# A change to a kernel

A Trainium2 kernel in raw Bass. Each change is traced through the code before it is run; then its result is given, and at the end why.

## The inputs

The reference program's inputs, by name, type and shape:

~~~text
x: float32 [3125, 64]
src: int32 [100000]
dst: int32 [100000]
edge_attr_128: float32 [100000, 128]
edge_attr_64: float32 [100000, 64]
edge_type_32: int32 [100000]
L0_gnn_relation_weight: float32 [32, 64, 64]
L0_gnn_res_w1: float32 [64, 64]
L0_gnn_res_w2: float32 [64, 64]
L2_gnn_W_f: float32 [256, 64]
L2_gnn_b_f: float32 [64]
L2_gnn_W_s: float32 [256, 64]
L2_gnn_b_s: float32 [64]
L3_gnn_W1l: float32 [64, 320]
L3_gnn_b1l: float32 [320]
L3_gnn_W1r: float32 [64, 320]
L3_gnn_b1r: float32 [320]
L3_gnn_att1: float32 [5, 64]
L3_gnn_bias1: float32 [64]
L3_gnn_W2l: float32 [64, 320]
L3_gnn_b2l: float32 [320]
L3_gnn_W2r: float32 [64, 320]
L3_gnn_b2r: float32 [320]
L3_gnn_att2: float32 [5, 64]
L3_gnn_bias2: float32 [64]
L3_gnn_Wfc: float32 [64, 64]
L3_gnn_bfc: float32 [64]
~~~

## The kernel

This version passes the check below. Parts that the changes do not touch are left out, as marked.

~~~python
from contextlib import ExitStack, contextmanager
import concourse.bass as bass
from concourse import mybir
P = 128
N, D = 3125, 64
E = 100000
R = 32
H = 5
HD = H * D
DE = 128
NB = N // 125
NR = P * NB
J = 784
EP = P * J
# ... lines 15 to 17 left out
K = 28
NCH = J // K
CE = 128
CH = EP // CE
# ... lines 22 to 26 left out
S = NT * TS
SP = 95
SQ = S // SP
assert S >= CH + N // WD + 1 and SP * SQ == S and NB % WD == 0
EG = 4
CW = P * EG
NC = EP // CW
WN = NB
NWIN = N // WN
WC = WN * H
LP, LQ = 108, 3
LS = LP * LQ
U = 6
FP = 16
assert LS >= NC + NWIN + 1 and LS % (2 * U) == 0 and NC % 2 == 0
WR = 42
ZC = D + 2
ZH = H * ZC
TR = ZH + D
KC = 12
# ... lines 47 to 50 left out
CR, CQ = 112, J // 112
PN, BP = 4, 8
# ... lines 53 to 61 left out
class Chain:
    def __init__(self, eng, sem):
        self.eng, self.sem, self.n, self.turn = eng, sem, 0, None
    def count(self):
        return self.n if self.turn is None else self.turn + self.n
    def mark(self, ins):
        self.n += 1
        ins.then_inc(self.sem, 1)
        return self.count()
    def wait(self, at=None):
        self.eng.wait_ge(self.sem, self.count() if at is None else at)
    def link(self, ins):
        self.mark(ins)
        self.wait()
    def begin(self, i, each):
        self.before, self.each, self.turn = self.n, each, i * each
    def end(self, turns):
        assert self.n - self.before == self.each, (self.n - self.before, self.each)
        self.n = self.before + self.each * turns
        self.turn = None
class Space:
# ... lines 83 to 85 left out
    def sb(self, name, shape, dt=f32):
        return self.ctx.enter_context(self.nc.sbuf_tensor(self.own(name), shape, dt))
    def ps(self, name, shape, dt=f32):
        return self.ctx.enter_context(self.nc.psum_tensor(self.own(name), shape, dt))
    def sem(self, name):
        self.sems.append(self.ctx.enter_context(self.nc.semaphore(self.own(name))))
        return self.sems[-1]
# ... lines 93 to 110 left out
def setup(nc, g, a):
# ... lines 112 to 120 left out
    g.idxEnd, g.idxCar = g.sb("idxEnd", [P, NB], i32), g.sb("idxCar", [P, NB], i32)
    g.idxStart, g.row0 = g.sb("idxStart", [P, NB], i32), g.sb("row0", [P, 1], i32)
    with phase(nc) as s:
# ... lines 124 to 131 left out
        cleared = s.sem("cleared")
# ... lines 133 to 206 left out
def first_tables(nc, g, a):
# ... lines 208 to 211 left out
    PT = NP // CR
    with phase(nc) as t:
# ... lines 214 to 224 left out
        last, last_i = t.sb("last", [CR, CQ]), t.sb("last_i", [CR, CQ], i32)
# ... lines 226 to 234 left out
        first_i, first = t.sb("first_i", [CH // 7, 7], i32), t.sb("first", [CH // 7, 7])
        ones, iotaI = t.sb("ones", [P, P]), t.sb("iotaI", [P, P], i32)
        diag = t.sb("diag", [CH // 7, 7, CH // 7])
        win, begin = t.sb("win", [P, CH]), t.sb("begin", [P, CH])
# ... lines 239 to 241 left out
        before = t.sb("before", [P, max(SQ, PT) + 1, CH], bf16)
# ... lines 243 to 252 left out
        with nc.Block() as block:
# ... lines 254 to 310 left out
            def _(pe):
                for b in range(NB):
# ... lines 313 to 317 left out
                    for h in range(2):
                        if b >= 1:
                            pe.wait_ge(half_out[h], b)
                        for q in range(2):
                            end = pe.matmul(psH[:, h, q * 512:(q + 1) * 512], xT[:, b % 2, :],
                                            w[:, (2 * h + q) * 512:(2 * h + q + 1) * 512], start=True, stop=True)
                        end.then_inc(half_made[h], 1)
                    if b == 1:
                        pe.wait_ge(wide, 1)
                        for q in range(7):
                            at = (q % 4) * (CH // 7)
                            end = pe.matmul(psX[:, q // 4, at:at + CH // 7], ones[0:CH // 7, :], diag[:, q, :],
# ... lines 330 to 333 left out
                for q in range(CQ):
                    end = pe.transpose(psX[:, q // 4, (q % 4) * CR:(q % 4 + 1) * CR], hps[:, q, :], g.ident[0:CR, 0:CR])
# ... lines 336 to 463 left out
class Tiles:
    GS = 4
    NG = (TS + GS - 1) // GS
# ... lines 467 to 470 left out
        self.hot = s.sb("hot", [P, 2, 2 * TS, P], bf16)
        self.tile = s.sb("tile", [P, 2, NB, TC], bf16)
        self.ps, self.iota = s.ps("psA", [P, self.RING, 512]), s.ps("ps_iota", [P, P])
# ... lines 474 to 478 left out
        at = bass.ds(tile * TS, TS) if not isinstance(tile, int) else slice(tile * TS, (tile + 1) * TS)
# ... lines 480 to 514 left out
        at = bass.ds(before * P, P) if not isinstance(before, int) else slice(before * P, (before + 1) * P)
# ... lines 516 to 519 left out
def relation_rows(nc, g, a):
    M = NP // BP // NCH
    PC, W = M * BP, BP * CE
# ... lines 523 to 525 left out
    with phase(nc) as s:
        stage, rows = s.sb("stage_i", [P, 2, K], i32), s.sb("rows_s", [P, 2, K, 2 * D])
        locs, near = s.sb("pair_loc", [P, 2, PC * CE], bf16), s.sb("near", [P, 2, W], bf16)
        hot, window = s.sb("pair_hot", [P, 2, W]), s.sb("window", [P, 2, BP, D])
# ... lines 530 to 533 left out
        two = lambda name: [s.sem(f"{name}{k}") for k in range(2)]
        locs_in, window_in, run_out, t_out, x_out = (two(n) for n in ("locs_in", "window_in", "run_out", "t_out", "x_out"))
        dve_c, copied, staged, numbered, laned, told = (
            s.sem(n) for n in ("dve_c", "copied", "staged", "numbered", "laned", "told"))
# ... lines 538 to 541 left out
        with nc.Block() as block:
# ... lines 543 to 552 left out
                def turn(i, first, last):
                    for k in range(2):
                        x = i * 2 + k
                        base = nc.values_load_multi_w_load_instructions(
                            g.pair_base[0:1, bass.ds(x * M, M)], engines=[mybir.EngineType.SP], min_val=0, max_val=NR // PN - BP,
                            skip_runtime_bounds_check_because="bounded where the table is made")[1]
                        for m in range(M):
                            n = k * M + m
                            sp.wait_ge(paired, batch(i, n) + 1)
                            sp.dma_start(window[:, n % 2], blocks[:, bass.ds(base[m], BP), 0:D]).then_inc(window_in[n % 2], 16)
                            if m == 2:
                                if not (last and k == 1):
                                    sp.wait_ge(hot_ready, x * M + 1)
                                    load_locs(x + 1, 1 - k)
                                if not (first and k == 0):
                                    tiles.store(sp, i * TB + (2 * k - 1), 1)
                            if m == 4 and not (first and k == 0):
                                store_runs(x - 1, 1 - k)
                            if m == 6:
                                tiles.store(sp, i * TB + 2 * k, 0)
# ... lines 573 to 595 left out
            def _(pe):
                tiles.pe_begin(pe)
                pe.sem_inc(paired, 2)
                with pe.Fori(0, NCH // 2) as i:
                    for n in range(2 * M):
# ... lines 601 to 612 left out
                        for at in (2 * m, 2 * m + 1):
                            r, part = 2 * k + at // Tiles.NG, at % Tiles.NG
# ... lines 615 to 618 left out
            def _(act):
# ... lines 620 to 632 left out
                def turn(i, last):
                    for n in range(2 * M):
                        k, m = divmod(n, M)
                        if n + 1 < 2 * M:
                            pair_hots(i, n + 1)
                        elif not last:
                            pair_hots(i + 1, 0)
                        for at in (2 * m, 2 * m + 1):
                            r, part = 2 * k + at // Tiles.NG, at % Tiles.NG
                            tiles.move(act, i * TB + r, r, part, i * (TB // 2) + r // 2)
                        if m == M - 1:
                            x = i * 2 + k
                            act.wait_ge(got[k], i * (16 * K) + 16 * K)
                            act.dma_start(g.t_rows.rearrange("p (j c) -> p j c", c=D)[:, bass.ds(x * K, K), :],
                                          rows[:, k, :, 0:D]).then_inc(t_out[k], 16)
                            act.dma_start(g.x_src.rearrange("(j p) c -> p j c", p=P)[:, bass.ds(x * K, K), :],
                                          rows[:, k, :, D:2 * D]).then_inc(x_out[k], 16)
# ... lines 650 to 659 left out
            def _(v):
# ... lines 661 to 680 left out
                before = c.n
# ... lines 682 to 694 left out
def relation_scores(nc, g):
    B, HK = 4, K // 2
    TURNS = NCH // B
    with phase(nc) as s:
# ... lines 699 to 708 left out
        hot, counted = ([s.sem(f"{n}{k}") for k in range(2)] for n in ("hot", "counted"))
        made, dve, degrees, total, before, sq, sqd = (
# ... lines 711 to 722 left out
        with nc.Block() as block:
# ... lines 724 to 752 left out
                def turn(i, last):
                    for k in range(B):
                        x = i * B + k
                        act.wait_ge(summed, x + (B + 1))
                        act.activation(ef[:, k], ef[:, k], ACT.Tanh).then_inc(tanh, 1)
                        if not last:
                            load_dst(act, mybir.EngineType.Activation, x + B, k, HK)
# ... lines 760 to 765 left out
            def _(v):
# ... lines 767 to 785 left out
                def add(i, k):
                    v.wait_ge(ef_in[k], i * 16 + 16)
                    v.wait_ge(z_in[k], i * (16 * K) + 16 * K)
                    v.tensor_tensor(ef[:, k], ef[:, k], dst_z[:, k], ALU.add).then_inc(summed, 1)
# ... lines 790 to 798 left out
                def turn(i, last):
                    for k in range(B):
                        if k + 1 < B:
                            add(i, k + 1)
                        elif not last:
                            add(i + 1, 0)
                        count(i, k)
                        reduce(i, k)
# ... lines 807 to 816 left out
                for h in range(2):
                    v.wait_ge(turned, h + 1)
                    lo, hi = (0, 4) if h == 0 else (4, CQ)
                    end = v.tensor_copy(rows[:, lo:hi, :], psS[0:CR, h, 0:(hi - lo) * CE].rearrange("r (q e) -> r q e", e=CE))
                end.then_inc(moved, 1)
                deg, cum, tot, start, has = (w[:, n, :] for n in range(5))
                t1, q, cross, end, t2 = (w[:, n, :] for n in range(5, 10))
# ... lines 824 to 858 left out
            def _(pe):
# ... lines 860 to 873 left out
                for q in range(CQ):
                    end = pe.transpose(psS[0:CR, q // 4, (q % 4) * CE:(q % 4 + 1) * CE], sj[:, q * CR:(q + 1) * CR], g.ident[:, :])
# ... lines 876 to 880 left out
def carry_over(nc, g, s, heads, first, last, out, combine):
# ... lines 882 to 885 left out
    ps = s.ps("ps_carry", [P, 2, P])
    pt = s.ps("ps_carried", [P, 2, D])
    ready, turned, scanned, back, chain = (s.sem(f"carry_{n}") for n in ("ready", "turned", "scanned", "back", "chain"))
# ... lines 889 to 973 left out
def scan_columns(v, out, data, prev, cont, first, last):
    for f in range(first, last):
        end = v.tensor_tensor_scan(out[:, :, f], cont, data[:, :, f], prev[:, f:f + 1], ALU.mult, ALU.add)
# ... lines 977 to 983 left out
        self.scanned, self.ready = s.sem("scanned"), s.sem("ready")
# ... lines 985 to 1006 left out
    def turn(self, act, i, k):
        act.wait_ge(self.scanned, i * 2 + k + 3)
        act.wait_ge(self.free[k], i + 1)
        act.activation(self.run[:, k], self.sums[:, k].rearrange("p c j -> p j c"), ACT.Copy).then_inc(self.ready, 1)
# ... lines 1011 to 1022 left out
def weighted_sums(nc, g):
    with phase(nc) as s:
# ... lines 1025 to 1028 left out
        dve_c, weighted, relaid, firsts = s.sem("dve_c"), s.sem("weighted"), s.sem("relaid"), s.sem("firsts")
        zero, zeroed, zeros = s.sb("zero_rows", [P, (EP + NR) * D // P // 16]), s.sem("zeroed"), s.sem("zeros_stored")
        with nc.Block() as block:
# ... lines 1032 to 1040 left out
            def _(v):
                c = Chain(v, dve_c)
                sums.dve_begin(c, v)
                def weigh(i, k):
                    c.link(v.tensor_copy(ws[:, k, :], g.score[:, 0, bass.ds((i * 2 + k) * K, K)]))
                    v.wait_ge(got[k], i * 16 + 16)
                    v.tensor_tensor(rows[:, k], rows[:, k], ws[:, k, :].unsqueeze(2).to_broadcast([P, K, D]),
                                    ALU.mult).then_inc(weighted, 1)
# ... lines 1049 to 1062 left out
                def turn(i, last):
                    weigh(i, 1)
                    scan(i, 0)
                    if not last:
                        weigh(i + 1, 0)
                    scan(i, 1)
                weigh(0, 0)
                before = c.n
# ... lines 1071 to 1095 left out
                def turn(i, last):
                    relay(i, 1)
                    sums.turn(act, i, 0)
                    if not last:
                        relay(i + 1, 0)
                    sums.turn(act, i, 1)
# ... lines 1102 to 1113 left out
        self.part, self.carried = s.sb("part", [P, NB, D]), s.sb("carried", [P, 2, D])
# ... lines 1115 to 1127 left out
    def add(self, v):
        v.wait_ge(self.got_e, 16 * NB)
        v.wait_ge(self.got_c, 16 * NB)
        v.tensor_tensor(self.out[:, :, :], self.out[:, :, :], self.part[:, :, :], ALU.add).then_inc(self.chain, 1)
        v.wait_ge(self.chain, 1)
# ... lines 1133 to 1182 left out
def node_linear(nc, g, srcs, weights, out):
    with phase(nc) as s:
        S, nout = len(srcs), out.shape[3]
# ... lines 1186 to 1189 left out
        turned, ready, made, evac = (s.sem(n) for n in ("turned", "ready", "made", "evac"))
# ... lines 1191 to 1218 left out
def layernorm(v, c, data, tmp, stat, var_ready, std_ready, at=1):
# ... lines 1220 to 1229 left out
def root(act, stat, var_ready, std_ready, at=1):
    act.wait_ge(var_ready, at)
    act.activation(stat[:, 2, :], stat[:, 1, :], ACT.Sqrt).then_inc(std_ready, 1)
def relation_output(nc, g, a, nbh):
    with phase(nc) as s:
# ... lines 1235 to 1238 left out
        ps = s.ps("psw", [D, 2, D])
# ... lines 1240 to 1279 left out
        self.later, self.last = t.sb("later", [TC, TC]), t.sb("last", [TC, TC])
# ... lines 1281 to 1290 left out
        later, last, mine, equal, cross = self.later, self.last, self.mine, self.equal, self.cross
# ... lines 1292 to 1417 left out
def add_norm(nc, g, terms, first=None):
# ... lines 1419 to 1433 left out
def put_nodes(nc, g, h):
    with phase(nc) as s:
        put, sent, got = s.sem("put"), s.pool_sem(g, 0), s.pool_sem(g, 1)
        with nc.Block() as block:
# ... lines 1438 to 1441 left out
            def _(pool):
# ... lines 1443 to 1446 left out
                pool.indirect_dma_start(g.row_start[:, :], None, g.table,
                                        bass.IndirectOffsetOnAxis(g.row0[:, 0:1], 0)).then_inc(got, 16)
# ... lines 1449 to 1472 left out
def gated_convolution(nc, g, a):
    G = 4
    NG = K // G
    SPR = 4
    with phase(nc) as s:
# ... lines 1478 to 1496 left out
        gate, core = s.sb("gate", [P, 4, G, D]), s.ps("core", [P, 2, G, D])
# ... lines 1498 to 1500 left out
        two = lambda name: [s.sem(f"{name}{k}") for k in range(2)]
        loaded_s, loaded_e, spread = (two(n) for n in ("starts_in", "ea_in", "spread"))
        got = [s.pool_sem(g, k) for k in range(2)]
        dve_c, pool_c, staged, w_in = s.sem("dve_c"), s.sem("pool_c"), s.sem("staged"), s.sem("w_in")
# ... lines 1505 to 1508 left out
        with nc.Block() as block:
# ... lines 1510 to 1526 left out
                def turn(i, last):
                    load_edges(i, 0)
                    load_starts(i, 1)
                    load_edges(i, 1)
                    if not last:
                        load_starts(i + 1, 0)
                    sums.store(sp, i, 0)
                    sp.wait_ge(sums.stored[0], i * 16 + 16)
                    sp.sem_inc(sums.free[0], 1)
# ... lines 1536 to 1581 left out
            def _(act):
# ... lines 1583 to 1587 left out
                def turn(i, first):
                    for n in range(2 * NG + 2):
                        if n == 4 and not first:
                            sums.turn(act, i - 1, 1)
                            sums.store(act, i - 1, 1)
                        if n == NG + 5:
                            sums.turn(act, i, 0)
                            act.wait_ge(sums.stored[1], i * 16 + 16)
                            act.sem_inc(sums.free[1], 1)
                        if n < 2 * NG:
                            act.wait_ge(turned, grp(i, 0, n) + ahead)
                            act.wait_ge(made, grp(i, 0, n) + (ahead - 2))
                            act.activation(bothT[:, n % 2], psB[:, n % 2], ACT.Copy).then_inc(both_out, 1)
                        if 1 <= n <= 2 * NG:
                            q = n - 1
                            act.wait_ge(made, grp(i, 0, q) + ahead)
                            if q >= 4:
                                act.wait_ge(low, grp(i, 0, q - 4) + 1)
                            act.activation(la[:, q % 4], psZ[:, q % 4], ACT.Abs).then_inc(chained, 1)
                            act.wait_ge(chained, i * (4 * NG) + 2 * q + 1)
                            act.activation(la[:, q % 4], la[:, q % 4], ACT.Exp, scale=-1.0).then_inc(chained, 1)
                            act.wait_ge(chained, i * (4 * NG) + 2 * q + 2)
                            act.activation(la[:, q % 4], la[:, q % 4], ACT.Ln, bias=1.0).then_inc(logs, 1)
                        if n >= 2:
                            q = n - 2
                            act.wait_ge(low, grp(i, 0, q) + 1)
                            act.activation(gate[:, q % 4], gate[:, q % 4], ACT.Exp).then_inc(sig, 1)
# ... lines 1615 to 1621 left out
            def _(v):
# ... lines 1623 to 1628 left out
                def spread_starts(i, k, part, parts):
# ... lines 1630 to 1633 left out
                    end = scan_columns(v, both[:, k], starts[:, k], both[:, 1 - k, K - 1, 0:D], cont_row,
# ... lines 1635 to 1649 left out
                def turn(i, last):
                    for n in range(2 * NG + 3):
                        if 0 <= n - 1 < SPR:
                            spread_starts(i, 1, n - 1, SPR)
                        if 0 <= n - NG - 1 < SPR and not last:
                            spread_starts(i + 1, 0, n - NG - 1, SPR)
                        if n >= 3:
                            multiply(i, n - 3)
                        if 1 <= n <= 2 * NG:
                            q = n - 1
                            v.wait_ge(logs, grp(i, 0, q) + 1)
                            if q >= 2:
                                v.wait_ge(multiplied, grp(i, 0, q - 2))
                            v.scalar_tensor_tensor(gate[:, q % 4], psZ[:, q % 4, :, 0:D], 0.0, la[:, q % 4, :, 0:D],
                                                   ALU.min, ALU.subtract)
                            v.scalar_tensor_tensor(core[:, q % 2], psZ[:, q % 4, :, D:2 * D], 0.0, la[:, q % 4, :, D:2 * D],
                                                   ALU.max, ALU.add).then_inc(low, 1)
                spread_starts(0, 0, 0, 1)
                before = c.n
# ... lines 1669 to 1712 left out
def window_steps(g, a, t, psW, psT):
    first_i, first = t.sb("wfirst_i", [NC // 2, 2], i32), t.sb("wfirst", [NC // 2, 2])
    ones, iotaI = t.sb("wones", [P, P]), t.sb("wiotaI", [P, WN], i32)
    diag, begin = t.sb("wdiag", [NC // 2, 2, NC // 2]), t.sb("wbegin", [P, NC])
    chunk_i, step_i = t.sb("wchunk_i", [P, 2, NC // 2], i32), t.sb("wstep_i", [LP, LQ], i32)
    before = t.sb("wbefore", [LP, LQ, NC], bf16)
    step, ch, chI = t.sb("wstep", [LP, LQ]), t.sb("wch", [LP, LQ]), t.sb("wchI", [LP, 2, LQ], i32)
    raw, loc = t.sb("wraw", [LP, LQ, CW], i32), t.sb("wloc", [LP, LQ, CW])
    loaded, made, dve, spread, wide, chosen, rows_in, ready, turned, kept, back = (
        t.sem(n) for n in ("loaded", "made", "dve", "spread", "wide", "chosen", "rows_in", "ready", "turned", "kept", "back"))
# ... lines 1723 to 1734 left out
    def prepare(pool):
        pool.memset(ones[:, :], 1.0).then_inc(made, 1)
        pool.iota(iotaI[:, :], pattern=[[1, WN]], base=0, channel_multiplier=0).then_inc(made, 1)
        pool.iota(chunk_i[:, :, :], pattern=[[1, 2], [2, NC // 2]], base=0, channel_multiplier=0).then_inc(made, 1)
        pool.iota(step_i[:, :], pattern=[[LP, LQ]], base=0, channel_multiplier=1).then_inc(made, 1)
    def gather(pool):
        pool.wait_ge(chosen, 1)
        for q in range(LQ):
            pool.indirect_dma_start(raw[:, q, :], None, a["dst"].rearrange("(c e) -> c e", e=CW),
                                    bass.IndirectOffsetOnAxis(chI[:, 0, q:q + 1], 0)).then_inc(got, 16)
        pool.wait_ge(got, LQ * 16)
        pool.sem_inc(rows_in, 1)
    def tensor(pe):
# ... lines 1748 to 1752 left out
        pe.wait_ge(ready, 1)
# ... lines 1754 to 1757 left out
    def vector(v):
# ... lines 1759 to 1788 left out
        v.sem_inc(ready, 1)
# ... lines 1790 to 1795 left out
def edge_tables(g, a, t, psP, psT):
# ... lines 1797 to 1805 left out
    part = t.sb("epart", [P, 1])
# ... lines 1807 to 1812 left out
    upto_out, upto_in, parted, counted, chosen, rows_in, ready, turned, tab, back = (
        t.sem(n) for n in ("upto_out", "upto_in", "parted", "counted", "chosen", "rows_in", "ready", "turned", "tab", "back"))
# ... lines 1815 to 1819 left out
    def sync(sp):
# ... lines 1821 to 1827 left out
        sp.wait_ge(ready, 1)
# ... lines 1829 to 1840 left out
    def gather(pool):
        pool.wait_ge(chosen, 1)
        pool.indirect_dma_start(dstX_i[:, :], None, a["dst"].rearrange("(c e) -> c e", e=CE),
                                bass.IndirectOffsetOnAxis(cx_i[:, 0:1], 0)).then_inc(got, 16)
        pool.indirect_dma_start(srcX_i[:, :], None, a["src"].rearrange("(c e) -> c e", e=CE),
                                bass.IndirectOffsetOnAxis(cx_i[:, 0:1], 0)).then_inc(got, 16)
        pool.wait_ge(got, 32)
        pool.sem_inc(rows_in, 1)
    def tensor(pe):
# ... lines 1850 to 1859 left out
        pe.wait_ge(ready, 1)
        pe.transpose(psT[:, 4, 0:XC], srcXF[:, :], g.ident[0:XC, 0:XC])
        pe.transpose(psT[:, 4, XC:2 * XC], locX[:, :], g.ident[0:XC, 0:XC]).then_inc(turned, 1)
    def vector(v):
# ... lines 1864 to 1920 left out
        v.sem_inc(ready, 1)
# ... lines 1922 to 1926 left out
def gat_edges(nc, g, h, selfs):
    G = 2
    NG = KC // G
    SLOTS = 4
    KS = 2 * KC // SLOTS
    GS = KS // G
    with phase(nc) as s:
# ... lines 1934 to 1936 left out
        locs, hot = s.sb("locs", [3 * WR, 2, KC * CE], bf16), s.sb("hot_t", [3 * WR, 2, KC * CE], bf16)
# ... lines 1938 to 1940 left out
        psZ = s.ps("psZ", [P, 4, G, 512])
        two = lambda name: [s.sem(f"{name}{k}") for k in range(2)]
        locs_in, sent, tab_put = (two(n) for n in ("locs_in", "sent", "tab_put"))
# ... lines 1944 to 1946 left out
        dve_c, staged, put, parts_in, cleared = (
            s.sem(n) for n in ("dve_c", "staged", "x_put", "parts_in", "cleared"))
        hot_made, made, added, prod, scored, neared = (s.sem(n) for n in ("hot_made", "made", "added", "prod", "scored", "neared"))
# ... lines 1950 to 1953 left out
        pick = lambda at: nc.values_load_multi_w_load_instructions(
            g.firsts[0:1, bass.ds(at, KC)], engines=[mybir.EngineType.PE], min_val=0, max_val=NWR - 1,
# ... lines 1956 to 1958 left out
        with nc.Block() as block:
            @block.sync
            def _(sp):
# ... lines 1962 to 1971 left out
                sp.wait_ge(cleared, 1)
# ... lines 1973 to 1981 left out
                def store(i, k, last):
# ... lines 1983 to 1985 left out
                    sp.dma_start(g.x_src.rearrange("(j p) c -> p j c", p=P)[:, bass.ds(i * (SLOTS * KS) + k * KS, KS), :],
                                 rows[:, k, :, ZH:TR]).then_inc(stored[k], 16)
                load_locs(0, 0)
                with sp.Fori(0, NK // 2 - 1) as i:
# ... lines 1990 to 2001 left out
            def _(pool):
                pool.memset(parts[:, whole, :], 0.0).then_inc(cleared, 1)
# ... lines 2004 to 2008 left out
                with pool.Fori(0, NK // 2) as i:
                    for k in range(SLOTS):
# ... lines 2011 to 2014 left out
                        for j in range(KS):
                            pool.indirect_dma_start(rows[:, k, j, :], None, g.node_rows,
                                                    bass.IndirectOffsetOnAxis(stage[:, k, j:j + 1], 0)).then_inc(got[k], 16)
            @block.tensor
            def _(pe):
# ... lines 2020 to 2035 left out
                with pe.Fori(0, NK // 2) as i:
                    for n in range(2 * NG):
                        k, m = divmod(n, NG)
                        if m == 0:
                            at = pick((i * 2 + k) * KC)
                            pe.wait_ge(hot_made, i * 2 + k + 3)
                        pe.wait_ge(prod, grp(i, n))
                        for j in range(G):
                            col = m * G + j
                            last = pe.matmul(psZ[:, n % 4, j, 0:ZH], hot[:, k, col * CE:(col + 1) * CE], parts[:, bass.ds(at[col], 1), :].rearrange("p o c -> p (o c)"),
# ... lines 2046 to 2048 left out
            def _(act):
                for b in range(NB):
# ... lines 2051 to 2053 left out
                    act.activation(xT[0:D, b % 2, :], psZ[0:D, 3, b % 2, 0:P], ACT.Copy).then_inc(n_ready, 1)
# ... lines 2055 to 2058 left out
                    act.activation(tab[:, b % 2, :], psZ[:, 0, b % 2, 0:ZH], ACT.Copy).then_inc(n_tab, 1)
                    if b >= 2:
                        act.wait_ge(sent[b % 2], 16 * (b // 2))
                    act.activation(x3[:, b % 2, 0, :], psZ[:, 1, b % 2, 0:ZH], ACT.Copy).then_inc(n_high, 1)
                act.sem_inc(hot_made, 2)
                with act.Fori(0, NK // 2) as i:
                    for k in range(2):
# ... lines 2066 to 2070 left out
                        act.activation(hot[:, k, :], near[:, :], ACT.Relu, bias=1.0, scale=-1.0).then_inc(hot_made, 1)
            @block.vector
            def _(v):
                c = Chain(v, dve_c)
# ... lines 2075 to 2087 left out
                def turn(i, last):
                    for n in range(2 * NG + 2):
                        if n < 2 * NG:
                            k, m = divmod(n, NG)
                            v.wait_ge(made, grp(i, n) + 2 * NG)
                            slot, at = divmod(n, GS)
                            if at == 0:
                                v.wait_ge(got[slot], i * (16 * KS) + 16 * KS)
                            here = psZ[:, n % 4, :, 0:ZH]
                            v.tensor_tensor(here, here, rows[:, slot, at * G:(at + 1) * G, 0:ZH], ALU.add).then_inc(added, 1)
                        if 1 <= n <= 2 * NG:
                            q = n - 1
                            v.wait_ge(added, grp(i, q))
                            if q % GS == GS - 1:
                                v.sem_inc(used[q // GS], 1)
                            v.wait_ge(scored, grp(i, q))
                            v.scalar_tensor_tensor(lz[:, q % 2], psZ[:, q % 4, :, 0:ZH], 0.0,
                                                   att.unsqueeze(1).to_broadcast([P, G, ZH]), ALU.max, ALU.mult).then_inc(prod, 1)
                        if n >= 2:
                            q = n - 2
                            k, m = divmod(q, NG)
                            v.wait_ge(prod, grp(i, q) + 4)
                            v.tensor_reduce(sc[:, k, m * G:(m + 1) * G, :], lz[:, q % 2].rearrange("p g (h c) -> p g h c", c=ZC),
                                            X, ALU.add).then_inc(scored, 1)
                            if m == NG - 1:
                                v.wait_ge(scored, grp(i, q) + 2)
                                c.link(v.tensor_copy(g.sj[:, :, bass.ds((i * 2 + k) * KC, KC)], sc[:, k].rearrange("p j h -> p h j")))
# ... lines 2115 to 2118 left out
                before = c.n
                with v.Fori(0, NK // 2 - 1) as i:
                    c.begin(i, 2)
                    c.turn = i * 2 + before
                    c.n = 0
                    turn(i, False)
                    c.n += before
                c.end(NK // 2 - 1)
                turn(NK // 2 - 1, True)
def gat_scores(nc, g):
    with phase(nc) as s:
        sxT, rowsE = s.sb("sxT", [XC, H, CE]), s.sb("rowsE", [CR, H, CQ, CE])
        psX, psS = s.ps("psX", [P, 2, 512]), s.ps("psS", [P, 4, 512])
        chain, turned, extra, merged, stored = (s.sem(n) for n in ("chain", "x_turned", "extra", "merged", "e_stored"))
        moved = [s.sem(f"moved{n}") for n in range(2)]
        with nc.Block() as block:
            @block.vector
            def _(v):
                c = Chain(v, chain)
# ... lines 2138 to 2158 left out
            def _(act):
                act.wait_ge(turned, 1)
                act.activation(sxT[:, 0:4, :], psX[0:XC, 0, :].rearrange("x (h e) -> x h e", h=4), ACT.Copy).then_inc(extra, 1)
                act.activation(sxT[:, 4, :], psX[0:XC, 1, 0:CE], ACT.Copy).then_inc(extra, 1)
                for n in range(0, 2 * H, 2):
                    act.wait_ge(merged, n + 1)
                    act.activation(rowsE[:, n // 2, 0:4, :].rearrange("r q e -> r (q e)"), psS[0:CR, n % 4, 0:4 * CE], ACT.Copy).then_inc(moved[0], 1)
# ... lines 2166 to 2180 left out
def gat_peaks(nc, g):
    with phase(nc) as s:
# ... lines 2183 to 2185 left out
        peaks, weight = s.sb("peaks_e", [P, J, H]), s.sb("weight_e", [P, J, H])
        chain, found, shifted, copied, exped, kept = (
            s.sem(n) for n in ("chain", "found", "shifted", "copied", "exped", "kept"))
        with nc.Block() as block:
            @block.vector
            def _(v):
                c = Chain(v, chain)
# ... lines 2193 to 2196 left out
                    c.link(v.tensor_tensor_scan(run[:, 0, :], pen[:, 0, :], g.score[:, h, :], -BIG, ALU.add, ALU.max))
                    c.link(v.tensor_tensor(run[:, 1, :], run[:, 0, :], g.isend[:, :], ALU.mult))
                    c.link(v.tensor_tensor_scan(total[:, h, ::-1], g.notend[:, ::-1], run[:, 1, ::-1], 0.0, ALU.mult, ALU.add))
                    c.mark(v.tensor_copy(ends[:, 0, h:h + 1], total[:, h, 0:1]))
                    c.link(v.tensor_copy(ends[:, 1, h:h + 1], total[:, h, J - 1:J]))
        carry_over(nc, g, s, H, ends[:, 0, :], ends[:, 1, :], carried[:, :, :], ALU.max)
        with nc.Block() as block:
            @block.vector
            def _(v):
                c = Chain(v, chain)
                c.n = 3 + 5 * H
                for n in range(2):
                    for h in range(H):
                        c.mark(v.scalar_tensor_tensor(total[:, h, :], pen[:, 1 + n, :], carried[:, n, h:h + 1],
                                                      total[:, h, :], ALU.add, ALU.max))
                    c.wait()
                v.sem_inc(found, 1)
                c.link(v.tensor_tensor(g.score[:, :, :], g.score[:, :, :], total[:, :, :], ALU.subtract))
                v.sem_inc(shifted, 1)
            @block.scalar
            def _(act):
                act.wait_ge(found, 1)
                act.activation(peaks[:, :, :].rearrange("p j h -> p h j"), total[:, :, :], ACT.Copy).then_inc(copied, 1)
                act.wait_ge(shifted, 1)
                act.activation(weight[:, :, :].rearrange("p j h -> p h j"), g.score[:, :, :], ACT.Exp).then_inc(exped, 1)
            @block.sync
            def _(sp):
                rows = lambda t: t.rearrange("(p j) h -> p (j h)", p=P)
                sp.wait_ge(copied, 1)
                sp.dma_start(rows(g.peaks[0:EP, :]), peaks[:, :, :].rearrange("p j h -> p (j h)")).then_inc(kept, 16)
                sp.wait_ge(exped, 1)
# ... lines 2228 to 2274 stand in the diff
                for k in range(2):
                    pe.sem_inc(stepped[k], 1)
                with pe.Fori(0, turns) as i:
# ... lines 2278 to 2284 stand in the diff
                                                 start=e == 0, stop=e == EG - 1)
# ... lines 2286 to 2336 stand in the diff
        prod, part = s.sb("prod", [P, 2, 2, HD]), s.sb("part", [P, NB, D])
        xl = s.sb("xl", [P, NB, ZH])
        xl_in = [s.sem(f"xl_in{n}") for n in range(NB // 5)]
        ps = s.ps("ps_out", [P, 4, 512])
        turned, cleared, chain, ready, exped, made, weighed = (
            s.sem(n) for n in ("den_in", "cleared", "chain", "ready", "exped", "made", "weighed"))
        flat = lambda t: t.rearrange("p b h -> p (b h)")
        with nc.Block() as block:
            @block.sync
            def _(sp):
                for n in range(NB // 5):
                    sp.dma_start(xl[:, 5 * n:5 * n + 5, :],
                                 g.node_rows.rearrange("(p b) c -> p b c", b=NB)[:, 5 * n:5 * n + 5, 0:ZH]).then_inc(xl_in[n], 16)
                sp.wait_ge(cleared, 1)
                sp.dma_start(flat(den[0:NWIN]), acc[D:D + 1, 0:NWIN * WC].rearrange("o (w f) -> o w f", f=WC)).then_inc(turned, 16)
            @block.tensor
            def _(pe):
                for b in range(NB):
                    if b >= 4:
                        pe.wait_ge(weighed, 3 * (b - 3))
                    for h in range(H):
                        last = pe.matmul(ps[0:NWIN, b % 4, h * D:(h + 1) * D], acc[:, b * H + h:NWIN * WC:WC],
                                         g.wlb[0:D + 1, h * D:(h + 1) * D], start=True, stop=True)
                    last.then_inc(made, 1)
            @block.scalar
            def _(act):
                act.wait_ge(ready, 1)
                act.activation(w[:, 0:2], w[:, 0:2], ACT.Exp).then_inc(exped, 1)
            @block.vector
            def _(v):
                c = Chain(v, chain)
                v.memset(den[:, :, :], 0.0).then_inc(cleared, 1)
                r, es, m, q = (w[:, n] for n in range(4))
                c.link(v.tensor_tensor(peak[:, :, :], peak[:, :, :], g.pen_node[:, :].unsqueeze(2).to_broadcast([P, NB, H]), ALU.add))
                c.link(v.tensor_tensor(m, peak[:, :, :], selfs[:, :, :], ALU.max))
                c.mark(v.tensor_tensor(r, peak[:, :, :], m, ALU.subtract))
                c.link(v.tensor_tensor(es, selfs[:, :, :], m, ALU.subtract))
                v.sem_inc(ready, 1)
# ... lines 2375 to 2385 left out
                for b in range(NB):
                    if b >= 2:
                        v.wait_ge(weighed, 3 * (b - 1))
                    v.wait_ge(made, b + 1)
                    v.tensor_tensor(heads(prod[0:NWIN, b % 2, 0, :]), heads(ps[0:NWIN, b % 4, 0:HD]), over(r[0:NWIN, b, :]),
                                    ALU.mult).then_inc(weighed, 1)
                    if b % 5 == 0:
                        v.wait_ge(xl_in[b // 5], 16)
                    v.tensor_tensor(heads(prod[:, b % 2, 1, :]), xl[:, b, :].rearrange("p (h c) -> p h c", h=H)[:, :, 0:D], over(es[:, b, :]), ALU.mult).then_inc(weighed, 1)
                    v.wait_ge(weighed, 3 * b + 2)
                    v.tensor_reduce(part[:, b, :], prod[:, b % 2].rearrange("p n (h c) -> p c n h", h=H), mybir.AxisListType.XY,
                                    ALU.add).then_inc(weighed, 1)
                v.wait_ge(weighed, 3 * NB)
                c.link(v.tensor_tensor(part[:, :, :], part[:, :, :], g.bias[:, :].unsqueeze(1).to_broadcast([P, NB, D]), ALU.add))
                c.link(v.tensor_scalar(out[:, :, :], part[:, :, :], 0.0, None, ALU.max))
def gat_layer(nc, g, a, layer, h, out):
    with phase(nc) as s:
        g.layer = s
        gat_weights(nc, g, a, layer)
        selfs, peak = s.sb("selfs", [P, NB, H]), s.sb("peak", [P, NB, H])
# ... lines 2406 to 2413 left out
        with phase(nc) as t:
            acc = t.sb("acc", [D + 1, (NWIN + 1) * WC])
            gat_sums(nc, g, acc, peak)
            gat_output(nc, g, acc, peak, selfs, out)
def build(nc, a, out):
# ... lines 2419 to 2423 left out
    g.x_src = scratch("x_src", (JX * P, D))
    g.scanned = scratch("scanned", (EP + P, D))
# ... lines 2426 to 2429 left out
    g.start_rows = scratch("start_rows", (EP + NR, D))
    g.peaks = scratch("peaks", (EP + P, H))
    g.edge_weight = scratch("edge_weight", (EP, H))
    g.node_rows, g.score_rows = scratch("node_rows", (NR, TR)), scratch("score_rows", (H, EP))
# ... lines 2434 to 2437 left out
    g.step_table = nc.dram_tensor("step_table", (2, LS), i32, kind="Internal").ap()
# ... lines 2439 to 2443 left out
    with g.ctx:
# ... lines 2445 to 2448 left out
        with phase(nc) as s:
            g.score = s.sb("score", [P, 1, J])
            with phase(nc) as t:
                g.hot = g.pairs = t
# ... lines 2453 to 2457 left out
        with phase(nc) as s:
# ... lines 2459 to 2463 left out
            with phase(nc) as t:
                copied = t.sem("copied")
                with nc.Block() as block:
                    @block.vector
                    def _(v):
                        v.tensor_copy(y[:, :, :], g.x[:, :, :]).then_inc(copied, 1)
                        v.wait_ge(copied, 1)
# ... lines 2471 to 2474 left out
        g.dloc, g.iota25 = g.sb("dloc", [P, LS, EG], bf16), g.sb("iota25", [P, WN], bf16)
        g.steps = g.sb("steps", [1, 2, LS], i32)
# ... lines 2477 to 2516 left out
def kernel(**inputs):
# ... lines 2518 to 2522 left out
    for short, name in _INS.items():
        v = np.ascontiguousarray(inputs[name])
        if short in _EDGES:
            pad = np.full((EP - E,) + v.shape[1:], _EDGES[short], v.dtype)
# ... lines 2527 to 2537 left out
~~~

## The check

Each version is built for the chip and then run in the instruction-level simulator with its race detector on. The run must end, and the outputs must be finite and agree with the reference within bounds. A version can fail by a data race, a semaphore race, a deadlock, NaN or inf, wrong values, a read of memory that it has not written, or a refusal by the build. The simulator fills memory that was never written with NaN and refuses most reads of bytes that still belong to an earlier tile.

## Change 1, to the kernel above

~~~diff
--- before.py
+++ after.py
@@ -2228,47 +2228,97 @@
                 sp.dma_start(rows(g.edge_weight), weight[:, :, :].rearrange("p j h -> p (j h)")).then_inc(kept, 16)
                 sp.wait_ge(kept, 32)
 def gat_sums(nc, g, acc, peak):
+    PIECE, AHEAD, OWN = 28, 2, 4
     with phase(nc) as s:
         xs, aw = s.sb("xs", [P, 2, U, EG, 80]), s.sb("aw", [P, 2, U, EG * H])
-        hot, A = s.sb("hotw", [P, 2, U * EG, WN], bf16), s.sb("A", [P, 2, U * EG, WC])
+        weights = s.sb("weights", [P, NC, EG * H])
+        A, part = s.sb("A", [P, 2, U * EG, WC]), s.sb("part_w", [D + 1, 2, U * WC])
+        hot = s.ps("hotw", [P, 2, U * EG, WN])
         ps = s.ps("ps_steps", [P, 2, 2, 512])
         two = lambda name: [s.sem(f"{name}{k}") for k in range(2)]
-        got_x, got_a, stepped = two("x_in"), two("a_in"), two("stepped")
-        ready, dve_c, marked, weighed, added = (s.sem(n) for n in ("ready", "dve_c", "marked", "weighed", "added"))
+        got_x, stepped = two("x_in"), two("stepped")
+        ready, marked, weighed, copied, added, laid = (
+            s.sem(n) for n in ("ready", "marked", "weighed", "copied", "added", "laid"))
+        cleared, piece_in = s.sem("cleared"), [s.sem(f"weights_in{n}") for n in range(2)]
         got_p = s.pool_sem(g, 0)
         turns = LS // (2 * U)
+        assert NC % PIECE == 0 and 2 * U * AHEAD <= PIECE
         slot = lambda k, j: ps[0:D + 1, k, j // 4, (j % 4) * WC:(j % 4 + 1) * WC]
         pick = lambda engine, n, at: nc.values_load_multi_w_load_instructions(
-            g.steps[0:1, n, bass.ds(at, U)], engines=[engine], min_val=0, max_val=NC - 1 if n == 0 else NWIN * WC,
+            g.steps[0:1, n, bass.ds(at, 2 * U)], engines=[engine], min_val=0, max_val=NC - 1 if n == 0 else NWIN * WC,
             skip_runtime_bounds_check_because="clamped where the table is made")[1]
+        def load_x(eng, k, j, at):
+            eng.dma_start(xs[:, k, j, :, 0:D],
+                          g.x_src[0:EP, :].rearrange("(c p e) d -> c p e d", p=P, e=EG)[bass.ds(at, 1)].rearrange("o p e d -> (o p) e d")
+                          ).then_inc(got_x[k], 16)
         with nc.Block() as block:
             @block.sync
             def _(sp):
+                for n in range(NC // PIECE):
+                    sp.dma_start(weights[:, n * PIECE:(n + 1) * PIECE, :],
+                                 g.edge_weight.rearrange("(c p e) h -> p c (e h)", p=P, e=EG)[:, n * PIECE:(n + 1) * PIECE, :]
+                                 ).then_inc(piece_in[min(n, 1)], 16)
                 sp.wait_ge(ready, 1)
                 with sp.Fori(0, turns) as i:
+                    at = pick(mybir.EngineType.SP, 0, i * (2 * U))
                     for k in range(2):
-                        at = pick(mybir.EngineType.SP, 0, (i * 2 + k) * U)
                         sp.wait_ge(stepped[k], i + 1)
-                        for j in range(U):
-                            sp.dma_start(xs[:, k, j, :, 0:D],
-                                         g.x_src[0:EP, :].rearrange("(c p e) d -> c p e d", p=P, e=EG)[bass.ds(at[j], 1)].rearrange("o p e d -> (o p) e d")
-                                         ).then_inc(got_x[k], 16)
+                        for j in range(OWN):
+                            load_x(sp, k, j, at[k * U + j])
             @block.scalar
             def _(act):
-                with act.Fori(0, turns) as i:
+                act.sem_inc(copied, 2)
+                def lay(x, k, at):
+                    act.wait_ge(weighed, x + 1)
+                    for j in range(U):
+                        act.activation(aw[:, k, j, :].unsqueeze(1), weights[:, bass.ds(at[k * U + j], 1), :], ACT.Copy).then_inc(laid, 1)
+                def copy(i, k):
+                    act.wait_ge(stepped[k], i + 2)
+                    act.wait_ge(added, i * (2 * U) + (k + 1) * U)
+                    act.activation(part[:, k, 0:4 * WC], ps[0:D + 1, k, 0, 0:4 * WC], ACT.Copy)
+                    act.activation(part[:, k, 4 * WC:U * WC], ps[0:D + 1, k, 1, 0:(U - 4) * WC], ACT.Copy).then_inc(copied, 1)
+                def turn(i, first):
+                    at = pick(mybir.EngineType.Activation, 0, i * (2 * U))
                     for k in range(2):
-                        at = pick(mybir.EngineType.Activation, 0, (i * 2 + k) * U)
-                        act.wait_ge(weighed, i * 2 + k + 1)
-                        for j in range(U):
-                            act.dma_start(aw[:, k, j, :],
-                                          g.edge_weight.rearrange("(c p e) h -> c p (e h)", p=P, e=EG)[bass.ds(at[j], 1)].rearrange("o p f -> (o p) f")
-                                          ).then_inc(got_a[k], 16)
+                        lay(i * 2 + k, k, at)
+                        if first:
+                            act.wait_ge(stepped[k], 1)
+                        else:
+                            copy(i - 1, k)
+                        for j in range(OWN, U):
+                            load_x(act, k, j, at[k * U + j])
+                act.wait_ge(ready, 1)
+                act.wait_ge(piece_in[0], 16)
+                for n in range(AHEAD):
+                    turn(n, n == 0)
+                act.wait_ge(piece_in[1], (NC // PIECE - 1) * 16)
+                with act.Fori(AHEAD, turns) as i:
+                    turn(i, False)
+                for k in range(2):
+                    copy(turns - 1, k)
             @block.gpsimd
             def _(pool):
                 pool.memset(xs[:, :, :, :, D:D + 1], 1.0).then_inc(ready, 1)
-                for b in range(NB):
-                    pool.indirect_dma_start(peak[:, b, :], None, g.peaks,
-                                            bass.IndirectOffsetOnAxis(g.idxEnd[:, b:b + 1], 0)).then_inc(got_p, 16)
+                pool.sem_inc(added, 2 * U)
+                pool.wait_ge(cleared, 1)
+                def turn(i):
+                    at = pick(mybir.EngineType.Pool, 1, i * (2 * U))
+                    for k in range(2):
+                        pool.wait_ge(copied, i * 2 + k + 3)
+                        for j in range(U):
+                            here = acc[:, bass.ds(at[k * U + j], WC)]
+                            pool.wait_ge(added, i * (2 * U) + k * U + (j + 2 * U))
+                            pool.tensor_tensor(here, here, part[:, k, j * WC:(j + 1) * WC], ALU.add).then_inc(added, 1)
+                for n in range(NB // 2):
+                    turn(n)
+                    for b in (2 * n, 2 * n + 1):
+                        pool.indirect_dma_start(peak[:, b, :], None, g.peaks,
+                                                bass.IndirectOffsetOnAxis(g.idxEnd[:, b:b + 1], 0)).then_inc(got_p, 16)
+                pool.indirect_dma_start(peak[:, NB - 1, :], None, g.peaks,
+                                        bass.IndirectOffsetOnAxis(g.idxEnd[:, NB - 1:NB], 0)).then_inc(got_p, 16)
+                with pool.Fori(NB // 2, turns) as i:
+                    turn(i)
+                pool.wait_ge(added, LS + 2 * U)
                 pool.wait_ge(got_p, 16 * NB)
             @block.tensor
             def _(pe):
@@ -2278,7 +2328,7 @@
                     for k in range(2):
                         pe.wait_ge(got_x[k], i * (16 * U) + 16 * U)
                         pe.wait_ge(weighed, i * 2 + k + 3)
-                        pe.wait_ge(added, i * 2 + k + 1)
+                        pe.wait_ge(copied, i * 2 + k + 1)
                         for j in range(U):
                             for e in range(EG):
                                 last = pe.matmul(slot(k, j), xs[:, k, j, e, 0:D + 1], A[:, k, j * EG + e, :],
@@ -2286,51 +2336,30 @@
                         last.then_inc(stepped[k], 1)
             @block.vector
             def _(v):
-                c = Chain(v, dve_c)
                 v.sem_inc(weighed, 2)
-                v.sem_inc(added, 2)
-                c.link(v.memset(acc[:, :], 0.0))
-                def mark(at, k):
-                    v.tensor_tensor(hot[:, k], g.dloc[:, bass.ds(at, U) if not isinstance(at, int) else slice(at, at + U), :].rearrange("p s n -> p (s n)").unsqueeze(2).to_broadcast([P, U * EG, WN]),
+                v.memset(acc[:, :], 0.0).then_inc(cleared, 1)
+                def mark(x, k):
+                    v.tensor_tensor(hot[:, k], g.dloc[:, bass.ds(x * U, U), :].rearrange("p s n -> p (s n)").unsqueeze(2).to_broadcast([P, U * EG, WN]),
                                     g.iota25[:, :].unsqueeze(1).to_broadcast([P, U * EG, WN]), ALU.is_equal).then_inc(marked, 1)
                 def weigh(i, k):
-                    v.wait_ge(got_a[k], i * (16 * U) + 16 * U)
+                    v.wait_ge(laid, i * (2 * U) + (k + 1) * U)
                     v.wait_ge(marked, i * 2 + k + 1)
                     v.wait_ge(stepped[k], i + 1)
                     v.tensor_tensor(A[:, k].rearrange("p f (n h) -> p f n h", h=H),
                                     hot[:, k].unsqueeze(3).to_broadcast([P, U * EG, WN, H]),
                                     aw[:, k].rearrange("p s (n h) -> p (s n) h", h=H).unsqueeze(2).to_broadcast([P, U * EG, WN, H]),
                                     ALU.mult).then_inc(weighed, 1)
-                def add(i, k):
-                    at = pick(mybir.EngineType.DVE, 1, (i * 2 + k) * U)
-                    v.wait_ge(stepped[k], i + 2)
-                    for j in range(U):
-                        here = acc[:, bass.ds(at[j], WC)]
-                        c.link(v.tensor_tensor(here, here, slot(k, j), ALU.add))
-                    v.sem_inc(added, 1)
-                def turn(i, k, first, last):
-                    weigh(i, k)
-                    if not last:
-                        v.wait_ge(weighed, i * 2 + k + 2)
-                        mark((i * 2 + k + 1) * U, 1 - k)
-                    if not first:
-                        add(i if k else i - 1, 1 - k)
+                def turn(i, last):
+                    for k in range(2):
+                        weigh(i, k)
+                        if not (last and k == 1):
+                            v.wait_ge(weighed, i * 2 + k + 2)
+                            mark(i * 2 + k + 1, 1 - k)
                 mark(0, 0)
-                before = c.n
-                turn(0, 0, True, False)
-                turn(0, 1, False, False)
-                first = c.n - before
-                with v.Fori(1, turns - 1) as i:
-                    c.begin(i - 1, 2 * U)
-                    c.turn = (i - 1) * (2 * U) + before + first
-                    c.n = 0
-                    turn(i, 0, False, False)
-                    turn(i, 1, False, False)
-                    c.n += before + first
-                c.end(turns - 2)
-                turn(turns - 1, 0, False, False)
-                turn(turns - 1, 1, False, True)
-                add(turns - 1, 1)
+                with v.Fori(0, turns - 1) as i:
+                    turn(i, False)
+                turn(turns - 1, True)
+                v.wait_ge(weighed, 2 * turns + 2)
 def gat_output(nc, g, acc, peak, selfs, out):
     with phase(nc) as s:
         den, w = s.sb("den", [P, NB, H]), s.sb("w_node", [P, 4, NB, H])
~~~

### Trace

1. Hunks in order.
 - Allocation: `weights` [P,196,20] fp32 and `part_w` [65,2,750] fp32 are new. `hot` moves from SBUF bf16 to PSUM fp32. New semaphores are `copied`, `laid`, `cleared` and `piece_in[0..1]`; `got_a` and `dve_c` go. `pick` loads 12 values.
 - sync: seven loads of `weights`, then x loads for j 0..3.
 - scalar: `lay` fills `aw`, `copy` moves `ps` to `part`, and x loads for j 4..5.
 - gpsimd: accumulates `part` into `acc`, with the `peak` gathers interleaved.
 - tensor: waits on `copied` instead of `added`.
 - vector: only memset, `mark` and `weigh` remain.

2. Constants. NC = 100352/512 = 196, NWIN = 125, WC = 125, LS = 324, U = 6, turns = 27. The asserts hold: 196 % 28 = 0 and 2*6*2 = 24 <= 28. `EG * H` = 20, so `weights` takes 15680 bytes per partition and `part_w` 6000, less 2400 for the old `hot`: growth of 19280 bytes. The visible gat_sums tensors come to `acc` 63000, `A` 24000, `xs` 15360, `aw` 960, plus these 21680, about 125000. Usable SBUF is about 208 KiB; the persistent tensors are partly left out, so no exact total can be formed.

3. PSUM. `hot` is 2*24*25*4 = 4800 bytes, three banks if rounded up. `ps` is 2*2*512*4 = 8192 bytes, four banks. Seven of eight fit, and gat_edges already fills all eight with `psZ`, so nothing persistent sits there. Does `ps` begin on a bank edge after a 4800-byte tensor? The printed code does not show the allocator's rounding; this stays a residual risk. If rounded, banks 0-2 are touched by VectorE alone and banks 3-6 by TensorE and ScalarE.

4. Operand legality. `mark` writes fp32 to PSUM from two SBUF inputs, a 4-byte write as the Trainium skill's PSUM page requires. `weigh` reads one PSUM input (`hot`) and one SBUF input (`aw`), within that page's limit of one PSUM tensor input. The GpSimd add reads `acc` and `part`, both SBUF; the PSUM operand of the former VectorE add is gone. Legal.

5. Who fills `weights` before `lay` reads it? Piece 0 increments `piece_in[0]` by 16; pieces 1..6 increment `piece_in[1]` to 96. ScalarE waits for 16, runs turns 0 and 1, then waits `(NC // PIECE - 1) * 16` = 96. Turns 0 and 1 use steps 0..23. Can step 23 name a chunk of 28 or more? Steps are one per chunk plus one per window change, per `LS >= NC + NWIN + 1`, so a chunk number would not exceed its step number: 23 at most, inside piece 0. The table's own arithmetic is partly left out, but the assert on AHEAD fits this. From turn 2 all pieces are in.

6. `aw` and `laid`. `lay(x,k)` waits `weighed` >= x+1. `weighed` starts at 2 and weigh x brings it to x+3, so x+1 means weigh x-2 is done, the last reader of that half. `weigh(i,k)` waits `laid` >= 12i + 6(k+1): 6 at (0,0), 162 at (13,0), 324 at (26,1). Each lay adds 6, in order. Exact.

7. `hot`. `mark(x+1,1-k)` waits `weighed` >= x+2, the value after weigh x-1, the last reader of `hot[1-k]`. `weigh` waits `marked` >= x+1. The last mark is x = 53, columns 318..323 of 324. `bass.ds(x * U, U)` now gets a plain integer for x = 0; the old turn(0,1) called `add(0,0)`, whose pick formed `bass.ds(0, U)`, so integers are accepted.

8. `ps` and `copied`. `copied` starts at 2; copy(i,k) brings it to 2i+k+3. PE turn (i,k) waits 2i+k+1, i.e. copy(i-1,k): 3 at (1,0), 54 at (26,1). Copy waits `stepped[k]` >= i+2; the initial 1 plus i+1 turns gives exactly PE (i,k). The first of its two activations carries no increment. The skill's PSUM page gives ScalarE's queue as strict FIFO, and `copied` rides on the later activation, so the earlier half is covered. Columns 0..499 and 500..749 match `slot` with four per bank.

9. `part` and `added`. `added` starts at 12. Copy(i,k) waits 12i+6(k+1), which is 12 plus the adds through (i-1,k), the last readers. GpSimd waits `copied` >= 2i+k+3, the right copy. Its chain waits 12i+6k+j+12 before each add: 12, 13, ..., 335 at (26,1,5), then the end wait 324+12 = 336. Every read-modify-write of `acc` waits for the previous one's completion, as overlapping windows need. The `acc` memset is joined through `cleared`.

10. `xs`. Both SP (4 loads) and ScalarE (2 loads) increment `got_x[k]`, 96 per turn. Could two turns mix, the hazard the DMA page warns about with a shared semaphore? Turn i's loads issue on SP after `stepped[k]` >= i+1 and on ScalarE after copy(i-1,k), which waits the same value; PE (i-1,k) had already taken all 96i. Only one turn's six loads are ever in flight per half, and PE waits for all. The ones column comes through `ready`, waited on by both issuers.

11. Deadlock. ScalarE turn i does lay(2i), copy(i-1,0), loads (i,0), then the k=1 set. Copy(i-1,0) needs PE (i-1,0), which needs lay, ScalarE's two loads from turn i-1 and copy(i-2,0), all earlier on ScalarE, and SP's four loads from turn i-1, which wait for `stepped[0]` >= i, i.e. PE (i-2,0); its `added` wait needs GpSimd (i-2,0), fed by copy(i-2,0). Copy(i-1,1) needs only turn i-1 things too. Turn 0 replaces the copy by `stepped` >= 1. After the loop, copy(26,0) and copy(26,1) wait 28. No cycle.

12. Gathers. n in 0..11 covers b 0..23, then 24: 25 gathers, end wait 400. Turns 0..11 unrolled, 12..26 looped. The unrolled GpSimd part loads 12 values twelve times; if registers were never reused that is a build risk. gat_edges holds two picks of 12 in one loop body, so 12 alone is fine; reuse is not visible.

13. Block end: `v.wait_ge(weighed, 56)` matches 2+54. GpSimd drains `added` and `got_p`, so gat_output reads finished `acc` and `peak`.

14. Forecast: every count closes. The riskiest new access is ScalarE's early read of `weights`, closed by `piece_in[0]` with 24 steps under 28 chunks. PSUM rounding, registers and SBUF space remain as unseen build risks; a pass is the likelier outcome.

Verdict before the run: it passes the check (chance of passing: 75 in 100).

### Result

The version passed the check. It also gave the right result on a Trainium2 chip.

## Why change 1 passed

A near version failed with a data race:

~~~text
RaceCondition: Single-core race (core 0)
WRITE(part_w) without proper synchronization with prior op READ(part_w) which is Pool instruction #2754, but this WRITE is only synchronized with Pool instructions through #2753.
Prior Instruction I-15096 :  PL TensorTensor out=[dt.float32@acc_set:R[Pool_tmp_15099][[15750, 65], [1, 125]]] in=[dt.float32@acc_set:R[Pool_tmp_15099][[15750, 65], [1, 125]], dt.float32@part_w_set+125:[[1500, 65], [1, 125]]] op=AluOpType.add  update:S[added_2]++1
[cut]
~~~

From that version to this one:

~~~diff
--- before.py
+++ after.py
@@ -2275,5 +2275,5 @@
                 def copy(i, k):
                     act.wait_ge(stepped[k], i + 2)
-                    act.wait_ge(added, i * (2 * U) + k * U + 1)
+                    act.wait_ge(added, i * (2 * U) + (k + 1) * U)
                     act.activation(part[:, k, 0:4 * WC], ps[0:D + 1, k, 0, 0:4 * WC], ACT.Copy)
                     act.activation(part[:, k, 4 * WC:U * WC], ps[0:D + 1, k, 1, 0:(U - 4) * WC], ACT.Copy).then_inc(copied, 1)
~~~

The place that could most easily have broken is the reuse of `part`. `copy(i, k)` on ScalarE overwrites a half whose six 125-column slices were read by six GpSimd adds. `added` starts at 2 * U = 12, and each add gives 1. When the last add of turn (i-1, k) is done, the count is 12i + 6(k + 1). The line `act.wait_ge(added, i * (2 * U) + (k + 1) * U)` asks for exactly that.

The near version asked for `i * (2 * U) + k * U + 1`, which is 12i + 6k + 1: only the first of the six reads. Its message fits. The prior operation is a Pool add with input `part_w_set+125`, which is k = 0, j = 1, and the write is ordered only through the instruction before it, j = 0. The writing instruction's id is cut; it is likely the first activation of `copy`, which writes `part[:, k, 0:4 * WC]` and so covers column 125.

The deciding rule comes from the message and the code: a write must be ordered after every earlier read of its bytes. The adds do run one at a time, since each waits for the previous `added` value, but that holds nothing on ScalarE. The other direction is held by `pool.wait_ge(copied, i * 2 + k + 3)`.

The trace in hindsight. The forecast was right. Step 9 decided it: it found that the wait of 12i + 6(k + 1) equals 12 plus the adds through (i-1, k), "the last readers", which is the count that the near version missed by five. The recount gives 335 before the last add, 336 at the end, 324 for `laid`, 54 for the last PE wait and 56 for `weighed`. Step 14 ranked the early read of `weights` as riskiest, though the near version broke at `part`. Steps 2, 3, 5 and 12 rested on left-out parts: total SBUF, PSUM placement, the step table and register reuse. The pass settles that the build accepts the space and the registers, and that placement and table gave no fault in these runs.

To carry over. When an accumulation moves to another engine through a staging buffer, check that the wait before refilling a half counts all the reads of that half (here six), since a wait met by the first read leaves the others racing with the write.
